# A change to a kernel

A Trainium2 kernel in raw Bass. Each change is traced through the code before it is run; then its result is given, and at the end why.

## The inputs

From the reference program:

~~~python
kernel_name = 'mk_vit_tower_cls_d1_tok_img256_r4_bac19c'
~~~

The reference program's inputs, by name, type and shape:

~~~text
x: float32 [8, 64, 128, 64]
cls_tok: float32 [1, 1, 64]
L0_tok_W: float32 [64, 1152]
L0_attn_WQ: float32 [64, 64]
L0_attn_WK: float32 [64, 64]
L0_attn_WV: float32 [64, 64]
L0_ffn_Wr: float32 [64, 8]
L0_ffn_br: float32 [8]
L0_ffn_W1: float32 [8, 64, 64]
L0_ffn_b1: float32 [8, 64]
L0_ffn_g1: float32 [8, 64]
L0_ffn_be1: float32 [8, 64]
L0_ffn_m1: float32 [8, 64]
L0_ffn_v1: float32 [8, 64]
L0_ffn_W2: float32 [8, 64, 64]
L0_ffn_b2: float32 [8, 64]
L0_ffn_g2: float32 [8, 64]
L0_ffn_be2: float32 [8, 64]
L0_ffn_m2: float32 [8, 64]
L0_ffn_v2: float32 [8, 64]
L0_ffn_Wo: float32 [8, 64, 64]
L0_ffn_bo: float32 [8, 64]
~~~

## The kernel

This version passes the check below. Parts that the changes do not touch are left out, as marked.

~~~python
from contextlib import ExitStack
import numpy as np
import concourse.bass as bass
from concourse import mybir
F32 = mybir.dt.float32
F32R = mybir.dt.float32r
ALU = mybir.AluOpType
ACT = mybir.ActivationFunctionType
AX = mybir.AxisListType.X
NB, C, T, V = 8, 64, 128, 64
D = 64
NTOK = 16
# ... lines 13 to 15 left out
NT = S // 128
# ... lines 17 to 20 left out
NEXP, NPAIR = 8, 4
CH = 512
QG = 4
# ... lines 24 to 36 left out
def tower(nc, x, cls_tok, tok_W, WQ, WK, WV, Wr, br, W1, b1, g1, be1, m1, v1,
          W2, b2, g2, be2, m2, v2, Wo, bo, ident_in, dft_in, out):
    ctx = ExitStack()
    def sb(name, shape, dt=F32):
        return ctx.enter_context(nc.sbuf_tensor(name, shape, dt))
# ... lines 42 to 45 left out
    with ctx:
# ... lines 47 to 52 left out
        xc = sb("xc", [128, NT, D])
        sq = sb("sq", [128, NT, D])
        e32 = [sb(f"e32_{i}", [128, NT, D]) for i in range(2)]
        gwp = sb("gwp", [128, QG, 2, 64])
        pick = sb("pick", [128, NPAIR, 2, D])
        bo2 = sb("bo2", [64, 2, D])
        xc2 = sb("xc2", [128, NT, D])
        e232 = sb("e232", [128, NT, D])
        facc = sb("facc", [128, 1, CH])
        eT = [sb(f"eT{i}", [128, CH]) for i in range(2)]
# ... lines 63 to 66 left out
        PT = [sb(f"PT{g}", [128, 4 * (g + 1), CH]) for g in range(2)]
        PTd = sb("PTd", [128, NT, CH])
        WB = PTd
        UT = sb("UT", [128, CH])
        U2 = [sb("U0", [128, CH]), UT]
# ... lines 72 to 74 left out
        E2T = sb("E2T", [128, NB, CH])
# ... lines 76 to 78 left out
        ident = sb("ident", [128, 128])
# ... lines 80 to 98 left out
        negc2 = sb("negc2", [128, NEXP])
        WrB = sb("WrB", [128, 2 * NEXP])
# ... lines 101 to 105 left out
        s1, c1 = bn_s[:, 0, :], bn_c[:, 0, :]
# ... lines 107 to 112 left out
        st = sb("st", [128, 4, NT])
        st2 = sb("st2", [128, 4, NT])
        pz = sb("pz", [128, 5, QG])
        pzl = sb("pzl", [128, 5, QG])
        cst = sb("cst", [128, 16])
# ... lines 118 to 123 stand in the diff
        ccx = sb("ccx", [8, D])
        e2c = sb("e2c", [8, D])
        e2cT = sb("e2cT", [64, 8])
        h1c = sb("h1c", [128, NPAIR, 8])
        t2c = sb("t2c", [64, NEXP, 8])
# ... lines 129 to 134 left out
        turn = EPs[:, 0:2496].rearrange("p (a d) -> p a d", d=D)
        sumO = xc2[:, 0:5, :]
# ... lines 137 to 142 stand in the diff
              [EPs[:, CH * e:CH * e + CH] for e in range(NEXP)]]
        yT = [UT, Z[:, 0:CH]]
        Sp = [pb(f"Sp{i}", [128, 2 * CH]) for i in range(2)]
        PTB = pb("PTB", [128, 2 * CH])
        PTp = [PTB[:, CH * i:CH * i + CH] for i in range(2)]
        MM = pb("MM", [128, 2 * CH])
        M0, M1 = MM[:, 0:CH], MM[:, CH:2 * CH]
        L1p = [[Sp[i][:, CH * c:CH * c + CH] for c in range(2)] for i in range(2)]
# ... lines 151 to 167 left out
        s_ready, negm_done, exp_done, tri_done, p_done, pt_ready, pt_done = (
            sem(n) for n in "s_ready negm_done exp_done tri_done p_done pt_ready pt_done".split())
        u_ready, u_done, o_ready, p0_arg, p0_exp, p0_done, tot_done, rinv_done = (
# ... lines 171 to 174 left out
        n2_sum, n2_mean, n2_cent, n2_sq, n2_ss, n2_var, n2_rstd = (
            sem(n) for n in "n2_sum n2_mean n2_cent n2_sq n2_ss n2_var n2_rstd".split())
        e2_done, facc_done, e2t_ready, e2t_done = (
# ... lines 178 to 180 left out
        l1_ready, h1_done, l2_ready, t_done = (
            sem(n) for n in "l1_ready h1_done l2_ready t_done".split())
        l3_ready, y_done, ysum_done, tr_ready, o_done, hw_done = (
            sem(n) for n in "l3_ready y_done ysum_done tr_ready o_done hw_done".split())
        oc_done = sem("oc_done")
        st_out = [sem(f"st_out{i}") for i in range(2)]
        once = {
            "pool_steps": """const_set const_set const_set const_set ag_z gwp_z bo_z wr_z u0_z pick_made pick_made pick_made c_var c_rstd bn_var bn_m bn_rstd bn_scale bn_ms bn_shift
                bn_c2z bn_diag bn_w2
# ... lines 190 to 201 stand in the diff
        def nth(step, n):
            engine, = (steps for steps in once.values() if step in steps)
            return [0, *(place + 1 for place, name in enumerate(engine) if name == step)][max(n, 0)]
        def up_to_last(batches):
            return min(batches, NB) if isinstance(batches, int) else batches
        def at(value):
            return max(value, 0) if isinstance(value, int) else value
        def bc(ap, n):
            return ap.unsqueeze(2).to_broadcast([ap.shape[0], ap.shape[1], n])
# ... lines 211 to 214 left out
        def chunks(t):
            if t < QG:
# ... lines 217 to 224 stand in the diff
            return L2p[p % 2 if NPAIR * b + p >= NPAIR * (NB - 1) - 1 else 0]
        def place(t):
            return 2 * (t % QG) + t // QG
        def tile_of(p, down):
            return NT - 1 - p if down else p
        def chunks_at(p, down):
            if not down:
                return chunks(p)
            t = NT - 1 - p
# ... lines 234 to 240 stand in the diff
        @block.sync
        def _(sp):
            sp.dma_start(ident[:, :], ident_in).then_inc(ld_first, 16)
# ... lines 244 to 293 left out
        def _(pool):
# ... lines 295 to 299 left out
            pool.memset(agT[:, :], 0.0).then_inc(pool_steps, 1)
            pool.memset(gwp[:, :, :, :], 0.0).then_inc(pool_steps, 1)
# ... lines 302 to 308 stand in the diff
            pool.tensor_tensor(turn[:, 22:NANG, :], bct(eye2[:, :], NANG - 22), bc(dft[:, 22:NANG], D), ALU.mult).then_inc(turn_high, 1)
            pool.wait_ge(turn_high, 1)
            pool.tensor_copy(pick[0:64, :, :, :], eye2[0:64, 0:NEXP].rearrange("p (a s) -> p a s", s=2)
                             .unsqueeze(3).to_broadcast([64, NPAIR, 2, D])).then_inc(pool_steps, 1)
            for s in range(2):
                pool.tensor_copy(pick[64:128, :, 1 - s, :], eye2[64:128, NEXP + s:2 * NEXP:2]
                                 .unsqueeze(2).to_broadcast([64, NPAIR, D])).then_inc(pool_steps, 1)
# ... lines 316 to 409 left out
            def last_batch(b):
# ... lines 411 to 413 left out
                tri(b, 4, True)
# ... lines 415 to 425 stand in the diff
                pool.wait_ge(pv_done, 2 * b + order + 1)
                hb = Hb(b, QG * g, QG)
                pool.tensor_tensor(hb, hb, pv[:, :, :], ALU.add).then_inc(pvs_done, 1)
            def class_h():
                pool.wait_ge(dve_steps, nth("k_a0", 1))
                pool.tensor_tensor(ccx[:, :], v0B[0:8, :], clsS[:, 6:7].to_broadcast([8, D]), ALU.mult).then_inc(pool_steps, 1)
                pool.wait_ge(pool_steps, nth("k_h1", 1))
                pool.tensor_tensor(h2c[:, :], ccx[:, :], c0B[0:8, :], ALU.add).then_inc(pool_steps, 1)
# ... lines 434 to 468 left out
        def _(act):
            def copy(dst, src):
                return act.activation(dst, src, ACT.Copy)
# ... lines 472 to 517 left out
            def expo(b, q, p, down=False):
                act.wait_ge(negm_done, at(8 * b + p + 1))
                act.wait_ge(p_done, at(8 * b + p - 1))
                t = tile_of(p, down)
                n = 128 * t
                act.activation(EP[:, p % 2, n:n + 128], W4[p % 4][:, n:n + 128], ACT.Exp, bias=negm[q][:, t:t + 1],
                               scale=-1.0).then_inc(exp_done, 1)
                if t > 0:
                    act.activation(EP[:, p % 2, 0:n], W4[p % 4][:, 0:n], ACT.Exp, bias=negm[q][:, t:t + 1],
                                   scale=-1.0).then_inc(left_done, 1)
            def pt_copy(b, p, down=False):
                t = tile_of(p, down)
                for i, k0, n in chunks_at(p, down):
                    act.wait_ge(pt_ready, at(NCH * b + i + 1))
                    g, tq = t // QG, t % QG
                    if t in ((QG - 1,) if down else (0, QG)):
                        act.wait_ge(u_ready, at(2 * (b - 1) + g + 1))
                    copy((PTd if down and g else PT[g])[:, k0:k0 + n, 128 * tq:128 * tq + 128],
                         PTp[i % 2][:, 0:128 * n].rearrange("p (k q) -> p k q", q=128)).then_inc(pt_done, 1)
# ... lines 537 to 548 stand in the diff
            def ln2_sq(b):
                act.wait_ge(n2_cent, at(b + 1))
                act.wait_ge(e2t_ready, at(b))
                act.activation(e232[:, :, :], xc2[:, :, :], ACT.Square).then_inc(n2_sq, 1)
            def e2t_copy(b, bank):
                act.wait_ge(e2t_ready, at(b + 1))
# ... lines 555 to 561 stand in the diff
                               bias=c1[:, p:p + 1], scale=s1[:, p:p + 1]).then_inc(h1_done, 2)
            z_copy(0)
            act.wait_ge(pe_steps, nth("bn_T", 1))
            copy(bn[:, :, :, :], M1[:, 320:360].rearrange("p (n l a) -> p n l a", n=5, l=2)).then_inc(act_steps, 1)
            h_copy(0)
            act.wait_ge(pe_steps, nth("c_e0T", 1))
            copy(e0T[:, :], M1[0:64, 3 * D:3 * D + 128]).then_inc(act_steps, 1)
# ... lines 569 to 588 left out
            def pairs(b, q, y_next=True):
# ... lines 590 to 605 left out
                pt_copy(b, 4)
                sr_copy(b + 1, 1 - q, M1[:, 0:2 * NT])
# ... lines 608 to 615 stand in the diff
                if y_next:
                    h_copy(b + 2)
                pt_copy(b, 6)
                expo(b + 1, 1 - q, 0, not y_next)
# ... lines 620 to 655 left out
                pairs(2 * j + 2, 0)
# ... lines 657 to 678 stand in the diff
            copy(UT[:, :], M1[:, :]).then_inc(u_done, 1)
            pt_copy(b, 4, True)
# ... lines 681 to 713 stand in the diff
            copy(wT[:, 0:256], M0[:, 0:256]).then_inc(act_steps, 1)
            copy(wTc[:, :], M0[0:NEXP, 256:384]).then_inc(act_steps, 1)
            for i in range(NPAIR):
                act.wait_ge(pe_steps, nth("q_bc", i + 1))
                copy(WB[:, 2 * i:2 * i + 2, :], Sp[i % 2][:, :].rearrange("p (e s) -> p e s", e=2)).then_inc(act_steps, 1)
            def y_copy(b):
                act.wait_ge(l3_ready, at(4 * b + 4))
                act.wait_ge(tr_ready, at(b - 1))
                copy(yT[b % 2][:, :], Q0 if b == NB - 1 else M1).then_inc(y_done, 1)
# ... lines 723 to 728 stand in the diff
                    h1_wide(n)
            y_copy(NB - 1)
        @block.vector
        def _(dve):
            dve.wait_ge(ld_first, 32)
            dve.tensor_tensor(eye2[:, :], ident[:, 0:D], ident[:, D:2 * D], ALU.add).then_inc(eye2_done, 1)
            dve.wait_ge(eye2_done, 1)
            dve.tensor_tensor(turn[:, 0:22, :], bct(eye2[:, :], 22), bc(dft[:, 0:22], D), ALU.mult).then_inc(turn_low, 1)
# ... lines 737 to 784 left out
            def mask(b, q, p, down=False):
                dve.wait_ge(tri_done, at(8 * b + p + 1))
                t = tile_of(p, down)
                if t > 0:
                    dve.wait_ge(left_done, at(7 * b + p + (1 if down else 0)))
                n = 128 * (t + 1)
                dve.scalar_tensor_tensor(out=W4[p % 4][:, 0:n], in0=W4[p % 4][:, 0:n], scalar=0.0, in1=EP[:, p % 2, 0:n],
                                         op0=ALU.not_equal, op1=ALU.mult,
                                         accum_out=rsum[q][:, t:t + 1]).then_inc(p_done, 1)
# ... lines 794 to 814 left out
            def o_norm(b, g):
                dve.wait_ge(o_ready, at(2 * b + g + 1))
                dve.wait_ge(h2_done, at(2 * b + g))
                dve.tensor_tensor(ot[:, :, :], M1[:, 0:QG * D].rearrange("p (t d) -> p t d", d=D), bc(pz[:, 3, :], D),
                                  ALU.mult).then_inc(ot_done, 1)
# ... lines 820 to 830 left out
            def ln2_e(b):
                dve.wait_ge(n2_rstd, at(b + 1))
                dve.tensor_tensor(e2tok, xc2[:, :, :].rearrange("p (c i) d -> p c i d", c=2),
                                  st2[:, 3, :].rearrange("p (c i) -> p c i", c=2).unsqueeze(3).to_broadcast([128, 2, QG, D]),
                                  ALU.mult).then_inc(e2_done, 1)
# ... lines 836 to 840 left out
            def class_max():
                dve.wait_ge(pe_steps, nth("k_r0T", 1))
                dve.tensor_reduce(clsS[:, 0:1], M0[0:8, 0:128], AX, ALU.min).then_inc(dve_steps, 1)
                dve.wait_ge(dve_steps, nth("k_max", 1))
                dve.tensor_scalar(clsS[:, 1:2], w00[0:8, 0:1], -SCALE, clsS[:, 0:1], ALU.mult, ALU.min).then_inc(dve_steps, 1)
                dve.wait_ge(dve_steps, nth("k_max2", 1))
                dve.scalar_tensor_tensor(out=clsS[:, 2:3], in0=w00[0:8, 0:1], scalar=SCALE, in1=clsS[:, 1:2],
                                         op0=ALU.mult, op1=ALU.add).then_inc(dve_steps, 1)
            def class_weight():
# ... lines 850 to 858 left out
            def class_centre():
                dve.wait_ge(pool_steps, nth("k_h2", 1))
                dve.reduce_sum(clsS[:, 7:8], h2c[:, :], AX).then_inc(dve_steps, 1)
                dve.wait_ge(dve_steps, nth("k_sum", 1))
                dve.tensor_scalar(clsS[:, 8:9], clsS[:, 7:8], -1.0 / D, None, ALU.mult).then_inc(dve_steps, 1)
                dve.wait_ge(dve_steps, nth("k_mean", 1))
                dve.tensor_scalar(ccx[:, :], h2c[:, :], clsS[:, 8:9], None, ALU.add).then_inc(dve_steps, 1)
# ... lines 866 to 945 left out
            def last_ss(name, half):
                dve.wait_ge(act_steps, nth("t_sq" + name, 1))
                dve.reduce_sum(st[:, 1, half], sq[:, half, :], AX).then_inc(dve_steps, 1)
            def last_add(t, pz_, o):
                dve.scalar_tensor_tensor(out=H[:, b, D * t:D * t + D], in0=o, scalar=pz_[:, 3, t % QG:t % QG + 1],
                                         in1=H[:, b, D * t:D * t + D], op0=ALU.mult, op1=ALU.add,
                                         accum_out=st[:, 0, t:t + 1]).then_inc(dve_steps, 1)
            def last_e(c, half):
                dve.wait_ge(pool_steps, nth("t_rstd" + "BA"[c], 1))
                return dve.tensor_tensor(eltok[:, c, :, :], xc[:, half, :], bc(st[:, 3, half], D), ALU.mult)
            A, B = slice(QG, NT), slice(0, QG)
            class_arg(b - 1, 0, 1)
            smax(b, 1, 2, True)
            smax(b, 1, 3, True)
# ... lines 960 to 1029 stand in the diff
            dve.reciprocal(gs9[:, 2, :], gs9[:, 1, :]).then_inc(dve_steps, 1)
            dve.wait_ge(dve_steps, nth("q_rc", 1))
            for r in range(2):
                dve.tensor_tensor(gwp[:, :, r, 0:2 * NEXP].rearrange("p i (c e) -> p i c e", c=2),
                                  gl9[:, 0:NT, :].rearrange("p (i c) e -> p i c e", c=2),
# ... lines 1035 to 1042 stand in the diff
                    dve.wait_ge(l2_ready, at(8 * b + e + 1))
                    dve.wait_ge(l3_ready, at(4 * (b - 1) + p - 3))
                    dve.scalar_tensor_tensor(out=t2[b % 2][e], in0=l2_bank(b, p)[s], scalar=negc2[:, e:e + 1], in1=WB[:, e, :],
                                             op0=ALU.max, op1=ALU.mult).then_inc(t_done, 1)
            def y_sum(b):
                dve.wait_ge(y_done, at(b + 1))
                dve.tensor_tensor(yT[b % 2][:, :], yP[b // (NB - 1)][0], yT[b % 2][:, :], ALU.add).then_inc(ysum_done, 1)
# ... lines 1050 to 1078 left out
        def _(pe):
            ON = dict(start=True, stop=True)
# ... lines 1081 to 1181 left out
            def score(b, q, p, down=False):
                t = tile_of(p, down)
                pe.wait_ge(g0_done if t < QG else g1_done, at(b + 1))
                pe.wait_ge(negm_done, at(8 * b + p - 1))
                pe.sem_inc(passed_pe)
                for s in range(2):
                    for c in range(2):
                        rows = slice(64 * c, 64 * c + 64)
                        ins = pe.matmul(Sp[p % 2][64 * s:64 * s + 64, CH * c:CH * c + CH],
                                        G[q][rows, 128 * t + 64 * s:128 * t + 64 * s + 64], eT[q][rows, :], **ON)
                ins.then_inc(s_ready, 1)
            def p_turn(b, p, late=0, paired=False, down=False):
                for i, k0, n in chunks_at(p, down):
# ... lines 1195 to 1210 left out
                    for k in range(n):
                        ins = pe.transpose(PTp[i % 2][:, 128 * k:128 * k + 128],
# ... lines 1213 to 1223 stand in the diff
                nk = QG * (g + 1)
                hi = nk if hi is None else hi
                if paired:
                    pe.wait_ge(pt_done, at(NCH * b + (NCH if g else QG)))
# ... lines 1228 to 1230 left out
                elif lo == 0:
                    pe.wait_ge(pt_done, at(NCH * b + (NCH if g else QG)))
                    pe.wait_ge(ot_done, at(2 * b + g))
                    if g == 0:
# ... lines 1235 to 1242 stand in the diff
                                    start=(k < 2), stop=(k >= nk - 2), skip_group_check=True)
# ... lines 1244 to 1250 stand in the diff
            def e2_turn(b, bank, paired=False, e2=e232):
                pe.wait_ge(e2_done, at(b + 1))
                if paired:
                    pe.wait_ge(negm_done, at(8 * (b + 2) + 1))
                for i in range(QG):
                    ins = pe.transpose(bank[:, 128 * i:128 * i + 128], e2[:, 2 * i:2 * i + 2, :], ident[:, :])
                ins.then_inc(e2t_ready, 1)
# ... lines 1258 to 1314 left out
            def layer1(n, free=None):
                b, p = n // NPAIR, n % NPAIR
                pe.wait_ge(e2t_done, b + 1)
# ... lines 1318 to 1328 stand in the diff
                        ins = pe.matmul(l1_bank(n)[64 * s:64 * s + 64, CH * c:CH * c + CH],
                                        W1f[rows, 128 * p + 64 * s:128 * p + 64 * s + 64], E2T[rows, b, :], **ON)
                ins.then_inc(l1_ready, 2)
# ... lines 1332 to 1354 left out
            def pairs(b, q, y_next=True, y_more=True):
# ... lines 1356 to 1381 left out
                p_turn(b, 5, paired=True)
                if y_next:
                    y_piece(b + 2, q, 6)
# ... lines 1385 to 1398 stand in the diff
                if not y_next:
                    pe.wait_ge(dve_steps, nth("bn_bo", 2))
                e2_turn(b - 1, Sp[0] if y_next else M0, paired=y_next)
# ... lines 1402 to 1417 left out
            def layer2(b, p):
                if b == 0 and p == 0:
                    pe.wait_ge(dve_steps, nth("c_m", 2))
                elif b == 0 and p == 1:
                    pe.wait_ge(dve_steps, nth("q_wbc", 1))
                elif b == 0 and p == 2:
                    pe.wait_ge(t_done, 2)
                else:
# ... lines 1426 to 1432 stand in the diff
                        half = 64 * (1 - s if c else s)
                        ins = pe.matmul(l2_bank(b, p)[c][half:half + 64, :], W2f[rows, p, :], h1[b % 4][rows, c, p, :], **ON)
                        if s == 1:
                            ins.then_inc(l2_ready, 1)
            def layer3(b, j):
                if j == 0 and b == 0:
                    pe.wait_ge(oc_done, 1)
                    pe.wait_ge(dve_steps, nth("q_wbc", 1))
# ... lines 1441 to 1457 left out
            def turn_out(b):
# ... lines 1459 to 1462 left out
                for i in range(QG):
                    ins = pe.transpose(yP[b // (NB - 1)][0][:, 128 * i:128 * i + 128], yT[b % 2][:, 128 * i:128 * i + 128], ident[:, :])
                ins.then_inc(tr_ready, 1)
            def weight_rows(i):
                if i < 2:
                    pe.wait_ge(h1_done, 22 + 2 * i)
                else:
                    pe.wait_ge(act_steps, nth("q_bcc", i - 1))
                for r in range(2):
                    rows = slice(64 * r, 64 * r + 64)
                    ins = pe.matmul(L1p[i % 2][r], pick[rows, i, :, :], wT[rows, :], **ON)
                ins.then_inc(pe_steps, 1)
            score(b, 1, 2, True)
# ... lines 1476 to 1493 stand in the diff
            for k in range(NT):
                q0 = 128 * max(0, k - QG)
                top = D if k % 4 in (1, 2) else 0
# ... lines 1497 to 1518 stand in the diff
            for i in range(1, QG):
                ins = pe.matmul(M0[:, D * i:D * i + D], U2[0][:, 128 * i:128 * i + 128], WVT[:, :], **ON)
# ... lines 1521 to 1550 stand in the diff
                for s in range(2):
                    rows = slice(64 * s, 64 * s + 64)
                    ins = pe.matmul(PTp[s][0:64, 8 * p:8 * p + 8], W2f[rows, p, :], h1c[rows, p, :], **ON)
            ins.then_inc(pe_steps, 1)
            layer1(10)
            layer1(11)
            layer2(0, 0)
            pe.wait_ge(dve_steps, nth("q_w", 2))
            for i in range(QG):
                pe.transpose((M0, M1)[i // 2][:, 128 * (i % 2):128 * (i % 2) + 128], gwp[:, i, :, :], ident[:, :])
            pe.wait_ge(dve_steps, nth("q_wc", 1))
            pe.transpose(M0[0:NEXP, 256:384], gw9[:, NT, :], ident[:, :]).then_inc(pe_steps, 1)
            pe.wait_ge(act_steps, nth("q_wTa", 1))
            pe.wait_ge(dve_steps, nth("q_wTd", 1))
            weight_rows(0)
            pe.wait_ge(act_steps, nth("q_wTc", 1))
            for i in range(QG):
                pe.matmul(M0[:, 128 * i:128 * i + 128], wT[0:64, 128 * i:128 * i + 128], bo2[:, :, :], **ON)
            pe.matmul(M1[:, 0:D], wTc[:, :], bo2[0:NEXP, 0, :], **ON).then_inc(pe_steps, 1)
            weight_rows(1)
            layer2(0, 1)
            weight_rows(2)
            layer2(0, 2)
            weight_rows(3)
# ... lines 1575 to 1580 left out
            layer2(0, 3)
            pe.wait_ge(act_steps, nth("c_y", 1))
# ... lines 1583 to 1589 stand in the diff
                layer3(b - 1, 3)
                layer2(b, 1)
                for n in L1_AT[b][0]:
                    layer1(n)
                layer2(b, 2)
# ... lines 1595 to 1627 left out
~~~

## The check

Each version is built for the chip and then run in the instruction-level simulator with its race detector on. The run must end, and the outputs must be finite and agree with the reference within bounds. A version can fail by a data race, a semaphore race, a deadlock, NaN or inf, wrong values, a read of memory that it has not written, or a refusal by the build. The simulator fills memory that was never written with NaN and refuses most reads of bytes that still belong to an earlier tile.

## Change 1, to the kernel above

~~~diff
--- before.py
+++ after.py
@@ -118,6 +118,7 @@
         gl9 = sb("gl9", [128, 9, NEXP])
         gw9 = sb("gw9", [128, 9, NEXP])
         gs9 = sb("gs9", [128, 3, 9])
+        glx = sb("glx", [128, 2, NT * NEXP])
         f64 = sb("f64", [64, 128])
         clsS = sb("clsS", [8, 16])
         h2c = sb("h2c", [8, D])
@@ -137,6 +138,7 @@
         wT = EPs[:, 0:CH]
         wTc = EPs[0:NEXP, CH:CH + 128]
         e2tok = e232[:, :, :].rearrange("p (i c) d -> p c i d", c=2)
+        XT = eT
         eltok = e32[0][:, :, :].rearrange("p (i c) d -> p c i d", c=2)
         O32 = [xc, xc2]
         t2 = [[(G[e // 2] if e < 4 else SN[:, (e - 4) // 2, :])[:, CH * (e % 2):CH * (e % 2) + CH] for e in range(NEXP)],
@@ -190,12 +192,12 @@
                 k_h1 k_h2 k_var k_rstd t_varA t_rstdA t_varB t_rstdB c_t""".split(),
             "act_steps": """c_sq a_copied a_copied a_copied a_copied bn_Tc c_e0Tc
                 bn_row bn_neg bn_neg bn_neg bn_neg bn_c2 bn_c2 c_ag c_ag c_vecc c_vecc
-                k_exp t_uac t_ubc k_sq t_sqA t_sqB k_eTc q_cmc q_exp q_wTa q_wTc q_bcc q_bcc q_bcc q_bcc c_y""".split(),
+                k_exp t_uac t_ubc t_sqA k_sq q_x6c t_sqB q_x7c q_cmc q_cmc q_exp q_wTa q_wTc q_bcc q_bcc q_bcc q_bcc c_y""".split(),
             "dve_steps": """c_sum c_mean c_cent wef_done wef_done wef_done c_ss c_e0 c_w00p c_w00
-                bn_bo bn_bo k_max k_max2 k_neg k_p0 k_tot k_rc k_a0 k_sum k_mean k_cent
-                t_hA t_hA t_hA t_hA t_meanA t_centA t_hB t_hB t_hB t_ssA t_hB t_meanB t_centB k_ss t_ssB k_e2 t_e c_hs c_ha c_h1
-                q_lga q_lgb q_mx q_sub c_m c_m q_sum q_rc q_w q_w q_wc q_wTd q_wbc""".split(),
-            "pe_steps": """a_ready bn_T c_e0T bn_rows c_vec q_bo k_r0T t_ua t_ub t_oa t_ob k_eT c_l1 q_lf q_lg c_l2
+                bn_bo bn_bo k_max k_max2 k_neg k_p0 k_tot k_rc k_a0
+                t_hA t_hA t_hA t_hA t_meanA t_centA k_sum k_mean k_cent t_hB t_hB t_hB t_hB t_meanB t_centB k_ss t_ssA t_ssB k_e2
+                q_lga q_x q_add q_x q_add q_mx q_sub t_e q_sum q_rc q_w q_w q_wc c_hs c_ha c_h1 q_wTd c_m c_m q_wbc""".split(),
+            "pe_steps": """a_ready bn_T c_e0T bn_rows c_vec q_bo k_r0T t_ua t_ub t_oa t_ob q_x6 q_x7 k_eT q_lg q_lc c_l1 c_l2
                 q_wT q_bc q_wb q_bc q_bc q_bc c_l3 c_tr""".split(),
         }
         pool_steps, act_steps, dve_steps, pe_steps = (sem(engine) for engine in once)
@@ -217,8 +219,7 @@
                 return [(t, 0, t + 1)]
             return [(QG + 2 * (t - QG), 0, QG), (QG + 2 * (t - QG) + 1, QG, t - QG + 1)]
         NCH = 12
-        L1_AT = {b: (range(10 + 3 * b, 12 + 3 * b), range(12 + 3 * b, 13 + 3 * b)) for b in range(1, 5)}
-        L1_AT.update({5: (range(25, 27), range(27, 29)), 6: (range(29, 31), range(31, 32)), 7: ((), ())})
+        L1_AT = {b: (range(11 + 3 * b, 13 + 3 * b), range(13 + 3 * b, 14 + 3 * b)) if b < NB - 1 else ((), ()) for b in range(1, NB)}
         def l2_bank(b, p):
             if (b, p) == (0, 1):
                 return yP[0]
@@ -234,7 +235,11 @@
             if t >= QG:
                 return [(2 * p, 0, QG), (2 * p + 1, QG, t - QG + 1)]
             return [(QG + p, 0, t + 1)]
-        NMID = 5
+        NMID = 4
+        L1_ORDER = [0, 1, 2, 3, 5, 7, 4, 6, *range(8, 32)]
+        def l1_bank_free(n):
+            seen = [m for m in L1_ORDER[NMID:L1_ORDER.index(n)] if m % 2 == n % 2]
+            return 2 * L1_ORDER.index(seen[-1]) + 2 if seen else 0
         def l1_bank(n):
             return PTB if n < NMID else Sp[n % 2]
         block = ctx.enter_context(nc.Block())
@@ -302,7 +307,7 @@
             pool.memset(bo2[:, :, :], 0.0).then_inc(pool_steps, 1)
             pool.wait_ge(pool_steps, nth("bo_z", 1))
             pool.memset(WrB[:, :], 0.0).then_inc(pool_steps, 1)
-            pool.memset(U2[0][:, 0:128], 0.0).then_inc(pool_steps, 1)
+            pool.memset(PT[0][:, 1, 0:128], 0.0).then_inc(pool_steps, 1)
             pool.memset(facc[:, :, :], 0.0).then_inc(facc_done, 1)
             pool.wait_ge(ld_first, 32)
             pool.wait_ge(eye2_done, 1)
@@ -415,11 +420,11 @@
                 add_tokens(b - 1, 1)
                 tri(b, 5, True)
                 add_up(b, 1, pz, 0)
+                class_h()
                 tri(b, 6, True)
                 tri(b, 7, True)
+                add_up(b, 0, pzl, 1)
                 ln2_rstd(b - 1)
-                class_h()
-                add_up(b, 0, pzl, 1)
             def add_up(b, g, pz_, order):
                 pool.wait_ge(a0_done, 2 * b + order + 1)
                 pool.tensor_tensor(pv[:, :, :], bc(pz_[:, 4, :], D), bct(v0B[:, :], QG), ALU.mult).then_inc(pv_done, 1)
@@ -537,12 +542,7 @@
             def u_copy(b, g):
                 act.wait_ge(u_ready, at(2 * b + g + 1))
                 act.wait_ge(o_ready, at(2 * b + g - 1))
-                if g == 0:
-                    act.wait_ge(pool_steps, nth("u0_z", 1))
-                    copy(U2[0][0:64, :], M1[0:64, :]).then_inc(u_done, 1)
-                    copy(U2[0][64:128, 128:CH], M1[64:128, 128:CH]).then_inc(u_done, 1)
-                else:
-                    copy(U2[1][:, :], M1[:, :]).then_inc(u_done, 1)
+                copy(U2[g][:, :], M1[:, :]).then_inc(u_done, 1)
             def class_exp(b, g):
                 act.wait_ge(p0_arg, at(2 * b + g + 1))
                 act.activation(pz[:, 1, :], pz[:, 0, :], ACT.Exp).then_inc(p0_exp, 1)
@@ -555,7 +555,7 @@
                 copy(E2T[:, bass.ds(b, 1), :], bank[:, 0:CH].unsqueeze(1)).then_inc(e2t_done, 1)
             def h1_wide(n):
                 b, p = n // NPAIR, n % NPAIR
-                act.wait_ge(l1_ready, 2 * n + 2)
+                act.wait_ge(l1_ready, 2 * L1_ORDER.index(n) + 2)
                 if b > 3:
                     act.wait_ge(l2_ready, 8 * (b - 4) + 2 * p + 2)
                 act.activation(h1[b % 4][:, :, p, :], l1_bank(n)[:, :].rearrange("p (c s) -> p c s", c=2), ACT.Relu,
@@ -608,8 +608,6 @@
                 expo(b, q, 6)
                 pt_copy(b, 5)
                 expo(b, q, 7)
-                if not y_next:
-                    h1_wide(1)
                 if y_next:
                     z_copy(b + 2)
                 u_copy(b, 0)
@@ -657,22 +655,25 @@
             pairs(NB - 3, 1)
             pairs(NB - 2, 0, y_next=False)
             b = NB - 1
+            A, B = slice(QG, NT), slice(0, QG)
             def last_sq(name, half):
                 act.wait_ge(dve_steps, nth("t_cent" + name, 1))
                 act.activation(sq[:, half, :], xc[:, half, :], ACT.Square).then_inc(act_steps, 1)
             class_exp(b - 1, 1)
             pt_copy(b, 0, True)
+            expo(b, 1, 2, True)
             pt_copy(b, 1, True)
-            expo(b, 1, 2, True)
             expo(b, 1, 3, True)
             u_copy(b - 1, 1)
-            h1_wide(2)
+            h1_wide(1)
+            act.wait_ge(dve_steps, nth("k_neg", 1))
+            act.activation(clsS[:, 3:4], clsS[:, 2:3], ACT.Exp).then_inc(act_steps, 1)
             pt_copy(b, 2, True)
+            expo(b, 1, 4, True)
             pt_copy(b, 3, True)
-            expo(b, 1, 4, True)
             expo(b, 1, 5, True)
             class_exp(b, 0)
-            h1_wide(3)
+            h1_wide(2)
             ln2_sq(b - 1)
             act.wait_ge(u_ready, 2 * b + 1)
             act.wait_ge(o_ready, 2 * b)
@@ -681,33 +682,34 @@
             expo(b, 1, 6, True)
             pt_copy(b, 5, True)
             expo(b, 1, 7, True)
-            act.wait_ge(dve_steps, nth("k_neg", 1))
-            act.activation(clsS[:, 3:4], clsS[:, 2:3], ACT.Exp).then_inc(act_steps, 1)
             act.wait_ge(p0_arg, 2 * b + 2)
             act.activation(pzl[:, 1, :], pzl[:, 0, :], ACT.Exp).then_inc(p0_exp, 1)
-            h1_wide(4)
+            h1_wide(3)
             pt_copy(b, 6, True)
+            pt_copy(b, 7, True)
             act.wait_ge(pe_steps, nth("t_ua", 1))
             copy(U2[0][:, 128:CH], M0[:, 128:CH]).then_inc(act_steps, 1)
-            pt_copy(b, 7, True)
             act.wait_ge(pe_steps, nth("t_ub", 1))
-            copy(U2[0][0:64, 0:128], Sp[0][0:64, 0:128]).then_inc(act_steps, 1)
-            h1_wide(5)
+            copy(U2[0][:, 0:128], Sp[0][:, 0:128]).then_inc(act_steps, 1)
+            last_sq("A", A)
             act.wait_ge(dve_steps, nth("k_cent", 1))
             act.activation(e2c[:, :], ccx[:, :], ACT.Square).then_inc(act_steps, 1)
-            last_sq("A", slice(QG, NT))
-            e2t_copy(b - 1, M1)
-            last_sq("B", slice(0, QG))
-            h1_wide(6)
+            h1_wide(5)
+            act.wait_ge(pe_steps, nth("q_x6", 1))
+            copy(XT[0][:, :], PTp[0][:, :]).then_inc(act_steps, 1)
+            last_sq("B", B)
+            act.wait_ge(pe_steps, nth("q_x7", 1))
+            copy(XT[1][:, :], M1[:, :]).then_inc(act_steps, 1)
+            h1_wide(7)
             act.wait_ge(pe_steps, nth("k_eT", 1))
             copy(e2cT[:, :], PTp[0][0:64, 128:136]).then_inc(act_steps, 1)
             copy(f64[:, :], PTp[0][0:64, 144:272]).then_inc(act_steps, 1)
-            h1_wide(7)
+            h1_wide(4)
+            h1_wide(6)
             h1_wide(8)
-            e2t_copy(b, M1)
-            h1_wide(9)
             act.wait_ge(dve_steps, nth("q_sub", 1))
             act.activation(gl9[:, :, :], gl9[:, :, :], ACT.Exp).then_inc(act_steps, 1)
+            h1_wide(9)
             h1_wide(10)
             h1_wide(11)
             act.wait_ge(pe_steps, nth("q_wT", 1))
@@ -723,6 +725,9 @@
             act.wait_ge(pe_steps, nth("c_l3", 1))
             copy(yTc[:, :], M1[0:64, 128:136]).then_inc(act_steps, 1)
             h1_wide(12)
+            act.wait_ge(e2t_ready, NB)
+            copy(E2T[:, NB - 2:NB, :], Sp[1][:, :].rearrange("p (b s) -> p b s", b=2)).then_inc(e2t_done, 2)
+            h1_wide(13)
             for b in range(1, NB):
                 y_copy(b - 1)
                 for n in (*L1_AT[b][0], *L1_AT[b][1]):
@@ -960,70 +965,67 @@
             mask(b, 1, 2, True)
             p0_rest(b - 1, 0, 1)
             mask(b, 1, 3, True)
+            class_max()
             smax(b, 1, 4, True)
             smax(b, 1, 5, True)
-            o_norm(b - 1, 1)
             class_arg(b, 1, 1, 0)
             mask(b, 1, 4, True)
+            o_norm(b - 1, 1)
+            mask(b, 1, 5, True)
             ln2_centre(b - 1)
-            mask(b, 1, 5, True)
-            class_max()
             smax(b, 1, 6, True)
             p0_rest(b, 1, 1, 0)
+            class_weight()
             smax(b, 1, 7, True)
             class_arg(b, 1, 0, 1, pzl)
+            mask(b, 1, 6, True)
             ln2_ss(b - 1)
-            mask(b, 1, 6, True)
-            class_weight()
             mask(b, 1, 7, True)
             p0_rest(b, 1, 0, 1, pzl)
-            class_centre()
             dve.wait_ge(pvs_done, 2 * b + 1)
             dve.wait_ge(o_ready, 2 * b + 1)
             for t in range(QG, NT):
                 last_add(t, pz, M1[:, D * (t - QG):D * (t - QG) + D])
             dve.wait_ge(dve_steps, nth("t_hA", QG))
             last_centre("A", A)
-            ln2_e(b - 1)
+            class_centre()
             dve.wait_ge(pvs_done, 2 * b + 2)
             dve.wait_ge(pe_steps, nth("t_oa", 1))
             for t in range(1, QG):
                 last_add(t, pzl, M0[:, D * t:D * t + D])
-            last_ss("A", A)
             dve.wait_ge(pe_steps, nth("t_ob", 1))
             last_add(0, pzl, Sp[0][:, CH:CH + D])
             dve.wait_ge(dve_steps, nth("t_hB", QG))
             last_centre("B", B)
             class_ss()
+            last_ss("A", A)
             last_ss("B", B)
             dve.wait_ge(pool_steps, nth("k_rstd", 1))
             dve.tensor_scalar(e2c[:, :], ccx[:, :], clsS[:, 11:12], None, ALU.mult).then_inc(dve_steps, 1)
-            dve.wait_ge(e2t_done, NB - 1)
-            dve.wait_ge(facc_done, NB - 1)
-            dve.tensor_tensor(facc[:, 0, :], facc[:, 0, :], E2T[:, b - 1, :], ALU.add).then_inc(facc_done, 1)
-            last_e(1, A).then_inc(dve_steps, 1)
-            dve.wait_ge(pe_steps, nth("c_l1", 1))
-            dve.tensor_tensor(h1c[:, :, :], PTp[1][:, 352:384].rearrange("p (a n) -> p a n", n=8), bc(s1, 8), ALU.mult).then_inc(dve_steps, 1)
-            dve.wait_ge(dve_steps, nth("c_hs", 1))
-            dve.tensor_tensor(h1c[:, :, :], h1c[:, :, :], bc(c1, 8), ALU.add).then_inc(dve_steps, 1)
-            dve.wait_ge(dve_steps, nth("c_ha", 1))
-            dve.tensor_scalar(h1c[:, :, :], h1c[:, :, :], 0.0, None, ALU.max).then_inc(dve_steps, 1)
-            last_e(0, B).then_inc(e2_done, 1)
-            dve.wait_ge(pe_steps, nth("q_lf", 1))
+            ln2_e(b - 1)
+            def router_part(i, logits, rstd):
+                dve.tensor_tensor(glx[:, i, :].rearrange("p (i c e) -> p i c e", i=QG, c=2),
+                                  logits.rearrange("p (c i e) -> p i c e", i=QG, c=2),
+                                  rstd.rearrange("p (c i) -> p i c", c=2).unsqueeze(3).to_broadcast([128, QG, 2, NEXP]),
+                                  ALU.mult).then_inc(dve_steps, 1)
+            def router_add(i):
+                dve.scalar_tensor_tensor(out=gl9[:, 0:NT, :], in0=glx[:, i, :].rearrange("p (t e) -> p t e", e=NEXP),
+                                         scalar=1.0 / NB, in1=gl9[:, 0:NT, :], op0=ALU.mult, op1=ALU.add).then_inc(dve_steps, 1)
+            dve.wait_ge(pe_steps, nth("q_lc", 1))
             dve.scalar_tensor_tensor(out=gl9[:, :, :], in0=M0[:, 0:72].rearrange("p (t e) -> p t e", e=NEXP), scalar=1.0 / NB,
                                      in1=bct(brB[:, :], 9), op0=ALU.mult, op1=ALU.add).then_inc(dve_steps, 1)
-            dve.wait_ge(pe_steps, nth("q_lg", 1))
-            dve.wait_ge(dve_steps, nth("q_lga", 1))
-            dve.scalar_tensor_tensor(out=gl9[:, 0:NT, :], in0=M0[:, 0:64].rearrange("p (t e) -> p t e", e=NEXP),
-                                     scalar=1.0 / NB, in1=gl9[:, 0:NT, :], op0=ALU.mult, op1=ALU.add).then_inc(dve_steps, 1)
-            dve.wait_ge(dve_steps, nth("q_lgb", 1))
+            router_part(0, M0[:, 128:192], st2[:, 3, :])
+            dve.wait_ge(dve_steps, nth("q_x", 1))
+            router_add(0)
+            dve.wait_ge(pool_steps, nth("t_rstdB", 1))
+            router_part(1, M1[:, 0:64], st[:, 3, :])
+            dve.wait_ge(dve_steps, nth("q_x", 2))
+            router_add(1)
+            dve.wait_ge(dve_steps, nth("q_add", 2))
             dve.reduce_max(gs9[:, 0, :], gl9[:, :, :], AX).then_inc(dve_steps, 1)
             dve.wait_ge(dve_steps, nth("q_mx", 1))
             dve.tensor_tensor(gl9[:, :, :], gl9[:, :, :], bc(gs9[:, 0, :], NEXP), ALU.subtract).then_inc(dve_steps, 1)
-            dve.wait_ge(pe_steps, nth("c_l2", 1))
-            for s in range(2):
-                dve.tensor_tensor(t2c[:, s:NEXP:2, :], (PTp[s][0:64, 0:32]).rearrange("p (a n) -> p a n", n=8),
-                                  bc(negc2[0:64, s:NEXP:2], 8), ALU.max).then_inc(dve_steps, 1)
+            last_e(1, A).then_inc(dve_steps, 1)
             dve.wait_ge(act_steps, nth("q_exp", 1))
             dve.reduce_sum(gs9[:, 1, :], gl9[:, :, :], AX).then_inc(dve_steps, 1)
             dve.wait_ge(dve_steps, nth("q_sum", 1))
@@ -1035,8 +1037,19 @@
                                   gs9[:, 2, 0:NT].rearrange("p (i c) -> p i c", c=2).unsqueeze(3).to_broadcast([128, QG, 2, NEXP]),
                                   ALU.mult).then_inc(dve_steps, 1)
             dve.tensor_tensor(gw9[:, NT:NT + 1, :], gl9[:, NT:NT + 1, :], bc(gs9[:, 2, NT:NT + 1], NEXP), ALU.mult).then_inc(dve_steps, 1)
+            dve.wait_ge(pe_steps, nth("c_l1", 1))
+            dve.tensor_tensor(h1c[:, :, :], PTp[1][:, 352:384].rearrange("p (a n) -> p a n", n=8), bc(s1, 8), ALU.mult).then_inc(dve_steps, 1)
+            dve.wait_ge(dve_steps, nth("c_hs", 1))
+            dve.tensor_tensor(h1c[:, :, :], h1c[:, :, :], bc(c1, 8), ALU.add).then_inc(dve_steps, 1)
+            dve.wait_ge(dve_steps, nth("c_ha", 1))
+            dve.tensor_scalar(h1c[:, :, :], h1c[:, :, :], 0.0, None, ALU.max).then_inc(dve_steps, 1)
             dve.wait_ge(pe_steps, nth("q_wT", 1))
             dve.tensor_copy(wT[:, 256:CH], M1[:, 0:256]).then_inc(dve_steps, 1)
+            last_e(0, B).then_inc(e2_done, 1)
+            dve.wait_ge(pe_steps, nth("c_l2", 1))
+            for s in range(2):
+                dve.tensor_tensor(t2c[:, s:NEXP:2, :], (PTp[s][0:64, 0:32]).rearrange("p (a n) -> p a n", n=8),
+                                  bc(negc2[0:64, s:NEXP:2], 8), ALU.max).then_inc(dve_steps, 1)
             def gated(b, p):
                 for s in range(2):
                     e = 2 * p + s
@@ -1213,11 +1226,11 @@
                                            W4[p % 4][:, 128 * (k0 + k):128 * (k0 + k) + 128], ident[:, :])
                     ins.then_inc(pt_ready, 1)
             def u_last(tiles, bank, lo):
-                products = [(k, max(lo, 128 * k)) for k in range(tiles)]
+                products = [(k, max(lo, 128 * k if k != 1 else 0)) for k in range(max(tiles, 2))]
                 for k, q0 in products:
                     top = D if k in (1, 2) else 0
                     ins = pe.matmul(bank[top:top + D, q0:max(lo + 128, CH if lo else 128)], e32[1][:, place(k), :],
-                                    PT[0][:, k, q0:max(lo + 128, CH if lo else 128)], start=(k < 2), stop=(k >= tiles - 2),
+                                    PT[0][:, k, q0:max(lo + 128, CH if lo else 128)], start=(k < 2), stop=(k >= len(products) - 2),
                                     skip_group_check=True)
                 ins.then_inc(pe_steps, 1)
             def u_group(b, q, g, lo=0, hi=None, paired=False):
@@ -1235,8 +1248,10 @@
                         pe.wait_ge(g0_done, up_to_last(b + 2))
                     else:
                         pe.wait_ge(e2t_done, at(b))
+                if g == 0 and lo == 0:
+                    pe.wait_ge(pool_steps, nth("u0_z", 1))
                 for k in range(lo, hi):
-                    q0 = 128 * max(0, k - QG * g)
+                    q0 = 128 * max(0, k - QG * g) if (g, k) != (0, 1) else 0
                     top = D if k % 4 in (1, 2) else 0
                     half = slice(top, top + D)
                     ins = pe.matmul(M1[half, q0:CH], e32[q][:, place(k), :], PT[g][:, k, q0:CH],
@@ -1244,7 +1259,7 @@
                 if hi == nk:
                     ins.then_inc(u_ready, 1)
             def o_group(b, g):
-                pe.wait_ge(u_done, at(3 * b + g + 2))
+                pe.wait_ge(u_done, at(2 * b + g + 1))
                 for i in range(QG):
                     ins = pe.matmul(M1[:, D * i:D * i + D], U2[g][:, 128 * i:128 * i + 128], WVT[:, :], **ON)
                 ins.then_inc(o_ready, 1)
@@ -1318,11 +1333,13 @@
                 if n < NMID:
                     pe.wait_ge(pt_done, free)
                 else:
-                    pe.wait_ge(h1_done, 2 * n - 2)
+                    pe.wait_ge(h1_done, l1_bank_free(n))
+                if n == 4:
+                    pe.wait_ge(dve_steps, nth("t_hB", QG))
                 if n == 12:
                     pe.wait_ge(act_steps, nth("q_bcc", 3))
                 if n == 13:
-                    pe.wait_ge(act_steps, nth("q_bcc", 4))
+                    pe.wait_ge(e2t_done, NB)
                 for s in range(2):
                     for c in range(2):
                         rows = slice(64 * c, 64 * c + 64)
@@ -1385,14 +1402,10 @@
                 u_group(b, q, 0, paired=True)
                 if y_next:
                     y_piece(b + 2, q, 7)
-                else:
-                    layer1(1, NCH * b + 8)
                 score(b + 1, 1 - q, 0, not y_next)
                 score(b + 1, 1 - q, 1, not y_next)
                 if y_next:
                     z_turn(b + 2)
-                else:
-                    pe.wait_ge(h1_done, 4)
                 p_turn(b, 6, paired=True)
                 o_group(b, 0)
                 p_turn(b, 7, paired=True)
@@ -1426,7 +1439,7 @@
                     pe.wait_ge(t_done, at(8 * b + 2 * p - (2 if NPAIR * b + p >= NPAIR * (NB - 1) - 1 else 0)))
                 if (b, p) == (NB - 2, 3):
                     pe.wait_ge(h1_done, 8 * (NB - 1) + 6)
-                pe.wait_ge(h1_done, 8 * b + 2 * p + 2)
+                pe.wait_ge(h1_done, 2 * L1_ORDER.index(NPAIR * b + p) + 2)
                 for c in range(2):
                     for s in range(2):
                         rows = slice(64 * s, 64 * s + 64)
@@ -1476,18 +1489,18 @@
             score(b, 1, 3, True)
             p_turn(b, 0, paired=True, down=True)
             p_turn(b, 1, paired=True, down=True)
-            u_group(b - 1, 0, 1, paired=True)
-            layer1(2, NCH * b + 4)
-            score(b, 1, 4, True)
-            score(b, 1, 5, True)
-            pe.wait_ge(h1_done, 6)
-            p_turn(b, 2, paired=True, down=True)
-            p_turn(b, 3, paired=True, down=True)
             pe.wait_ge(r0_done, NB)
             pe.wait_ge(e2t_done, b - 1)
             pe.transpose(M0[0:8, 0:128], r0min[:, :], ident[:, :]).then_inc(pe_steps, 1)
+            u_group(b - 1, 0, 1, paired=True)
+            layer1(1, NCH * b + 4)
+            score(b, 1, 4, True)
+            score(b, 1, 5, True)
+            pe.wait_ge(h1_done, 4)
+            p_turn(b, 2, paired=True, down=True)
             o_group(b - 1, 1)
-            layer1(3, NCH * b + 8)
+            p_turn(b, 3, paired=True, down=True)
+            layer1(2, NCH * b + 8)
             score(b, 1, 6, True)
             score(b, 1, 7, True)
             pe.wait_ge(ot_done, 2 * b)
@@ -1497,22 +1510,21 @@
                 ins = pe.matmul(M1[top:top + D, q0:CH], e32[1][:, place(k), :], PTd[:, k, q0:CH],
                                 start=(k < 2), stop=(k >= NT - 2), skip_group_check=True)
             ins.then_inc(u_ready, 1)
-            pe.wait_ge(h1_done, 8)
+            pe.wait_ge(h1_done, 6)
             p_turn(b, 4, paired=True, down=True)
             p_turn(b, 5, paired=True, down=True)
-            pe.wait_ge(u_done, 3 * b + 1)
+            pe.wait_ge(u_done, 2 * b + 1)
             for i in range(QG):
                 ins = pe.matmul(M1[:, D * i:D * i + D], UT[:, 128 * i:128 * i + 128], WVT[:, :], **ON)
             ins.then_inc(o_ready, 1)
-            layer1(4, NCH * b + 10)
-            pe.wait_ge(h1_done, 10)
+            layer1(3, NCH * b + 10)
+            pe.wait_ge(h1_done, 8)
             p_turn(b, 6, paired=True, down=True)
-            pe.wait_ge(negm_done, 8 * NB)
-            layer1(5)
             pe.wait_ge(pt_done, NCH * b + 11)
             pe.wait_ge(dve_steps, nth("k_max", 1))
             u_last(QG, M0, 128)
             p_turn(b, 7, paired=True, down=True)
+            pe.wait_ge(negm_done, 8 * NB)
             pe.wait_ge(pt_done, NCH * NB)
             u_last(1, Sp[0], 0)
             pe.wait_ge(act_steps, nth("t_uac", 1))
@@ -1521,30 +1533,38 @@
             ins.then_inc(pe_steps, 1)
             pe.wait_ge(act_steps, nth("t_ubc", 1))
             pe.matmul(Sp[0][:, CH:CH + D], U2[0][:, 0:128], WVT[:, :], **ON).then_inc(pe_steps, 1)
-            pe.wait_ge(dve_steps, nth("t_hA", QG))
-            e2_turn(b - 1, M1)
-            pe.wait_ge(dve_steps, nth("t_hB", QG))
-            layer1(6)
+            layer1(5)
+            def x_turn(x, bank):
+                for i in range(QG):
+                    ins = pe.transpose(bank[:, 128 * i:128 * i + 128], x[:, 2 * i:2 * i + 2, :], ident[:, :])
+                ins.then_inc(pe_steps, 1)
+            pe.wait_ge(n2_cent, b)
+            x_turn(xc2, PTp[0])
+            layer1(7)
+            pe.wait_ge(dve_steps, nth("t_centB", 1))
+            x_turn(xc, M1)
+            layer1(4)
+            pe.wait_ge(act_steps, nth("q_x6c", 1))
+            pe.wait_ge(facc_done, NB - 1)
+            for i in range(QG):
+                pe.matmul(M0[:, 16 * i:16 * i + 16], facc[:, 0, 128 * i:128 * i + 128], WrB[:, :], **ON)
+            for i in range(QG):
+                pe.matmul(M0[:, 128 + 16 * i:144 + 16 * i], XT[0][:, 128 * i:128 * i + 128], WrB[:, :], **ON)
             pe.wait_ge(dve_steps, nth("k_e2", 1))
             pe.transpose(PTp[0][0:64, 128:136], e2c[:, :], ident[0:8, 0:8])
             pe.matmul(PTp[0][0:64, 144:272], e2c[:, :], onesf[0:8, 0:128], **ON).then_inc(pe_steps, 1)
-            layer1(7)
-            pe.wait_ge(act_steps, nth("q_cmc", 1))
+            pe.wait_ge(act_steps, nth("q_x7c", 1))
+            for i in range(QG):
+                ins = pe.matmul(M1[:, 16 * i:16 * i + 16], XT[1][:, 128 * i:128 * i + 128], WrB[:, :], **ON)
+            ins.then_inc(pe_steps, 1)
+            pe.wait_ge(act_steps, nth("q_cmc", 2))
+            pe.matmul(M0[:, 64:72], f64[:, :], WrB[0:64, 0:NEXP], **ON).then_inc(pe_steps, 1)
+            layer1(6)
             for p in range(NPAIR):
                 ins = pe.matmul(PTp[1][:, 352 + 8 * p:360 + 8 * p], W1f[0:64, 128 * p:128 * p + 128], e2cT[:, :], **ON)
             ins.then_inc(pe_steps, 1)
             layer1(8)
-            pe.wait_ge(facc_done, NB)
-            for i in range(QG):
-                pe.matmul(M0[:, 16 * i:16 * i + 16], facc[:, 0, 128 * i:128 * i + 128], WrB[:, :], **ON)
-            pe.matmul(M0[:, 64:72], f64[:, :], WrB[0:64, 0:NEXP], **ON).then_inc(pe_steps, 1)
-            e2_turn(b, M1, e2=e32[0])
             layer1(9)
-            pe.wait_ge(e2t_done, NB)
-            pe.wait_ge(dve_steps, nth("q_lga", 1))
-            for i in range(QG):
-                ins = pe.matmul(M0[:, 16 * i:16 * i + 16], E2T[:, b, 128 * i:128 * i + 128], WrB[:, :], **ON)
-            ins.then_inc(pe_steps, 1)
             pe.wait_ge(pool_steps, nth("bn_w2", 1))
             pe.wait_ge(dve_steps, nth("c_h1", 1))
             for p in range(NPAIR):
@@ -1583,7 +1603,14 @@
             pe.transpose(M1[0:8, 192:192 + D], yTc[:, :], ident[0:64, 0:64]).then_inc(pe_steps, 1)
             layer1(12)
             layer3(0, 0)
+            pe.wait_ge(act_steps, nth("q_bcc", 4))
+            pe.wait_ge(e2_done, NB)
+            for c, e2 in enumerate((e232, e32[0])):
+                for i in range(QG):
+                    ins = pe.transpose(L1p[1][c][:, 128 * i:128 * i + 128], e2[:, 2 * i:2 * i + 2, :], ident[:, :])
+            ins.then_inc(e2t_ready, 2)
             layer3(0, 1)
+            layer1(13)
             for b in range(1, NB):
                 layer2(b, 0)
                 layer3(b - 1, 2)
~~~

### Trace

1. Hunks in diff order.
- glx [128,2,64], 512 B per partition; XT is an alias of eT.
- Step tables reordered for ACT, DVE and PE.
- L1_AT, NMID=4, L1_ORDER and l1_bank_free are new or changed.
- u0_z memset moves from U2[0] to PT[0][:,1,0:128].
- Pool last_batch: class_h earlier, ln2_rstd last.
- u_copy: one full copy, so u_done counts 2 per batch.
- h1_wide waits l1_ready by L1_ORDER; the ACT tail is reordered and E2T is copied in pairs.
- DVE tail reordered: the router takes raw xc2 and xc; h1c and t2c work moves later.
- PE: u_last, u_group, o_group, layer1, layer2 waits, tail order, x_turn, late e2 transposes.

2. Zero block. Is PT[0][:,1,0:128] still zero when read? `pt_copy` writes `PT[g][:, k0:k0+n, 128*tq:...]`; tile 0 has n=1, so only k=0 is written in columns 0:128, and tiles 1 to 3 write columns 128 and up. In the down pass g=1 goes to PTd. In u_group, k=1 now has q0=0, so M1 rows 64:128 columns 0:128 are written, and the full copy to U2 reads written PSUM. u_group waits u0_z. u_last(1,...) runs k=0 and k=1 over 0:128, filling both halves of Sp[0]. Aliases in lines 72 to 78 are left out.

3. u_done. Batch 0 gives 1, 2; batch 3 gives 7, 8; batch 6 gives 13, 14; the UT copy gives 15. o_group waits 2b+g+1, so 14 for (6,1), and the last wait is 2·7+1=15. The counts agree.

4. L1 order. PE issues 1, 2, 3, 5, 7, 4, 6, 8, 9, ...; ACT drains 1, 2, 3, 5, 7, 4, 6, 8, 9, ... (layer 0 is left out). l1_bank_free(5)=0, (7)=10, (4)=0, (6)=14, (8)=16, (9)=12, (10)=18. For 5, Sp[1] is released by `pe.wait_ge(negm_done, 8 * NB)`. For 4, Sp[0] was last read by last_add(0), and `if n == 4` waits t_hB QG. The PTB uses 1, 2, 3 are followed by h1_done 4, 6, 8 before the next p_turn. The banks are ordered.

5. Tail of batch 7, engine against engine. ACT now waits k_neg before pt_copy 2. class_max follows mask 3, which needs expo 3, issued earlier on ACT; its k_r0T is issued by PE ahead of u_group. Pool class_h waits k_a0 before tri 6; DVE class_weight precedes mask 6 and needs only k_exp. o_norm(6,1) now follows mask 4; tri 4 precedes add_tokens, and tri 5 follows it, with mask 5 after o_norm. No cycle appears here. o_norm reads pz[:,3,:] before p0_rest(b,1,1,0) is issued; the body of class_arg is left out.

6. Router layout. xc2 is in natural tile order, so x_turn and WrB give column 8t+e with t=4c+i (taking WrB as block diagonal; its fill is left out). gl9 uses the e2tok order (i c). `logits.rearrange("p (c i e) -> p i c e")` and the matching rstd view convert between them. facc_done 7 means the memset plus batches 0 to 5; batches 6 and 7 are added through glx. Each router_add waits its q_x, which also counts the previous gl9 write. The arithmetic matches.

7. M0 and M1. x_turn(xc, M1) waits t_centB, after all reads of o in M0 and M1. The facc products follow it on M0. DVE reads after q_lc; the next PE writes there wait q_w 2. XT[0] and XT[1] overwrite eT after q_x6 and q_x7, which PE issues behind the last score. These are ordered.

8. Step tables. DVE emission is q_lga, q_x, q_add, q_x, q_add, q_mx, q_sub, t_e, q_sum, q_rc, q_w, q_w, q_wc, c_hs, c_ha, c_h1, q_wTd, c_m, c_m, which equals the list. PE emission q_x6, q_x7, k_eT, q_lg, q_lc, c_l1, c_l2, q_wT equals its list.

9. Moved t2c work. It was formerly before `q_exp`; now DVE runs `dve.wait_ge(pe_steps, nth("q_wT", 1))`, the copy of wT, last_e(0,B), then `dve.wait_ge(pe_steps, nth("c_l2", 1))` and the two c_m increments. Who needs c_m? `if b == 0 and p == 0: pe.wait_ge(dve_steps, nth("c_m", 2))` in layer2, which the change leaves alone. PE's order after c_l2 is `layer1(10)`, `layer1(11)`, `layer2(0, 0)`, `pe.wait_ge(dve_steps, nth("q_w", 2))`, the gwp transposes, then `pe.transpose(M0[0:NEXP, 256:384], gw9[:, NT, :], ident[:, :]).then_inc(pe_steps, 1)`, which is q_wT.

10. Can another increment satisfy either wait? After c_l2, pe_steps is one short of q_wT, and neither layer1 nor layer2 increments it (they raise l1_ready and l2_ready). On DVE, q_wTd and both c_m increments lie behind the q_wT wait, so dve_steps stays at c_h1, three short of c_m 2. PE stops in layer2(0,0) on DVE, and DVE stops on PE's later transpose. The Trainium skill's architecture overview gives each engine its own instruction stream, meeting the others only through semaphores; nothing else can release either wait. Before the change c_m preceded the q_wT wait, so the loop is new.

11. Reach. c_h1 needs only c_l1, and c_l2 needs c_h1 and bn_w2, so both engines do arrive at these waits. The late e2 transposes into Sp[1] and `e2t_done, 2` lie beyond the stop and never run.

12. Weighing: the preceding places close as far as the printed lines show. The PE/DVE cycle over c_m and q_wT holds on every schedule and comes before any output of the expert layers, so a deadlock is the forecast.

Verdict before the run: it deadlocks (chance of passing: 3 in 100).

### Result

The version deadlocked.

~~~text
DeadlockException: Deadlock detected!
simulate(): machine quiescent with 18 timeline(s) still parked — deadlock:
  core 0 I-118: parked on SemWait { wait: SyncWait { sync_type: semaphore, id: 182, ant_name: Some("oc_done"), wait_mode: sem_ge_imm, wait_value: Some(1), wait_reg: None }, receive_overhead_ns: 0 }
  core 0 I-1457: parked on SemWait { wait: SyncWait { sync_type: semaphore, id: 188, ant_name: Some("pe_steps"), wait_mode: sem_ge_imm, wait_value: Some(19), wait_reg: None }, receive_overhead_ns: 8 }
  core 0 I-2436: parked on SemWait { wait: SyncWait { sync_type: semaphore, id: 188, ant_name: Some("pe_steps"), wait_mode: sem_ge_imm, wait_value: Some(19), wait_reg: None }, receive_overhead_ns: 7 }
[cut]
~~~

## Trying a fix

Steps 9 and 10 found this. `pe_steps` with `wait_value: Some(19)` is `q_wT`, the nineteenth PE step; `oc_done` lies downstream. The rest is cut. The t2c work must precede DVE's `q_wT` wait; moving it there leaves PE's order and bank guard alone.

~~~diff
--- before.py
+++ after.py
@@ -197,5 +197,5 @@
                 bn_bo bn_bo k_max k_max2 k_neg k_p0 k_tot k_rc k_a0
                 t_hA t_hA t_hA t_hA t_meanA t_centA k_sum k_mean k_cent t_hB t_hB t_hB t_hB t_meanB t_centB k_ss t_ssA t_ssB k_e2
-                q_lga q_x q_add q_x q_add q_mx q_sub t_e q_sum q_rc q_w q_w q_wc c_hs c_ha c_h1 q_wTd c_m c_m q_wbc""".split(),
+                q_lga q_x q_add q_x q_add q_mx q_sub t_e q_sum q_rc q_w q_w q_wc c_hs c_ha c_h1 c_m c_m q_wTd q_wbc""".split(),
             "pe_steps": """a_ready bn_T c_e0T bn_rows c_vec q_bo k_r0T t_ua t_ub t_oa t_ob q_x6 q_x7 k_eT q_lg q_lc c_l1 c_l2
                 q_wT q_bc q_wb q_bc q_bc q_bc c_l3 c_tr""".split(),
@@ -1044,11 +1044,11 @@
             dve.wait_ge(dve_steps, nth("c_ha", 1))
             dve.tensor_scalar(h1c[:, :, :], h1c[:, :, :], 0.0, None, ALU.max).then_inc(dve_steps, 1)
-            dve.wait_ge(pe_steps, nth("q_wT", 1))
-            dve.tensor_copy(wT[:, 256:CH], M1[:, 0:256]).then_inc(dve_steps, 1)
-            last_e(0, B).then_inc(e2_done, 1)
             dve.wait_ge(pe_steps, nth("c_l2", 1))
             for s in range(2):
                 dve.tensor_tensor(t2c[:, s:NEXP:2, :], (PTp[s][0:64, 0:32]).rearrange("p (a n) -> p a n", n=8),
                                   bc(negc2[0:64, s:NEXP:2], 8), ALU.max).then_inc(dve_steps, 1)
+            dve.wait_ge(pe_steps, nth("q_wT", 1))
+            dve.tensor_copy(wT[:, 256:CH], M1[:, 0:256]).then_inc(dve_steps, 1)
+            last_e(0, B).then_inc(e2_done, 1)
             def gated(b, p):
                 for s in range(2):
~~~

PE raises `c_l2` before `layer2(0, 0)`, so both `c_m` increments now arrive without `q_wT`, and PE can go on to the `gwp` transposes. The table moves with the code, so the counts agree; `q_wTd` stays ahead of `q_wbc`. No space is added. The risk is what the stop hid: the late transposes into `Sp[1]`, the paired E2T copy and reuse of aliased buffers in left-out lines. The printed counts there close, which favours a pass. Chance of passing: 77 in 100.

The patched version passed the check.

The run confirms that the stop is gone and that nothing behind it fails the check; the patched version was not run on a chip. The patch cures the fault. It gives up the last part of the move of the t2c work, which still stands behind the `q_exp` wait: the `wT` copy again waits behind `c_l2` on DVE. The try says that the t2c work must precede DVE's `q_wT` wait, which is too strict: moving `layer2(0, 0)` behind the transpose that raises `q_wT` on PE would also break this loop. Its use of the banks rests on left-out lines. That `oc_done` lies downstream is a guess at left-out lines.

## Why change 1 failed

The rule comes from the code. A stream that waits on a count cannot go on to issue the instruction that raises another count.

Before the change the t2c pair stood ahead of the `q_exp` wait on DVE, so its increments did not depend on the later gwp transposes.

A chip would hang too: the Trainium skill's architecture overview has engines run separate streams that meet only through semaphores.

The trace in hindsight. The forecast was right. Steps 9 and 10 decided it, and their counts hold.

Step 11 is false in "c_h1 needs only c_l1". On DVE's queue it also lies behind the `q_exp` wait, the q_w pair and q_wc. The conclusion survives, because PE issues `layer1(8)` before its c_h1 wait, so ACT's exponent can run.

The failing run could not test what lies beyond the stop. The patched version leaves the banks, the zero block and the router layout as the change made them, and it passed. Steps 2, 4, 5 and 6 rest partly on left-out lines: the aliases, layer 0, the class_arg and class_weight bodies and the WrB fill.

To carry over. When work is moved down one engine's stream past a wait, list the semaphore counts it supplies. For each engine that waits on them, check whether the increment the moved work now waits for is issued after that engine's wait, or depends on it through another engine.
